# A change to a kernel

A Trainium2 kernel in raw Bass. Each change is traced through the code before it is run; then its result is given, and at the end why.

## The inputs

From the reference program:

~~~python
kernel_name = 'mk_vit_tower_postln_d2_tok_img768_r4_0d3096'
~~~

The reference program's inputs, by name, type and shape:

~~~text
x: float32 [64, 96, 96, 3]
L0_tok_W_proj: float32 [768, 192]
L0_tok_b_proj: float32 [192]
L0_tok_pos_table: float32 [36, 192]
L0_attn_W_Q: float32 [12, 192, 64]
L0_attn_b_Q: float32 [12, 64]
L0_attn_W_K: float32 [12, 192, 64]
L0_attn_b_K: float32 [12, 64]
L0_attn_W_V: float32 [12, 192, 64]
L0_attn_b_V: float32 [12, 64]
L0_attn_W_O: float32 [12, 64, 192]
L0_attn_b_O: float32 [192]
L0_ffn_gumbel_weights: float32 [3]
L0_ffn_n1l_g: float32 [192]
L0_ffn_n1l_b: float32 [192]
L0_ffn_n1s_g: float32 [192]
L0_ffn_n1s_b: float32 [192]
L0_ffn_w_qkv: float32 [192, 576]
L0_ffn_w_proj: float32 [192, 192]
L0_ffn_b_proj: float32 [192]
L0_ffn_n2l_g: float32 [192]
L0_ffn_n2l_b: float32 [192]
L0_ffn_n2s_g: float32 [192]
L0_ffn_n2s_b: float32 [192]
L0_ffn_w_fc1: float32 [192, 768]
L0_ffn_b_fc1: float32 [768]
L0_ffn_w_fc2: float32 [768, 192]
L0_ffn_b_fc2: float32 [192]
L1_attn_w_qkv: float32 [576, 192]
L1_attn_b_qkv: float32 [576]
L1_attn_w_proj: float32 [192, 192]
L1_attn_b_proj: float32 [192]
L1_ffn_router_w: float32 [192, 8]
L1_ffn_w_gate: float32 [8, 192, 192]
L1_ffn_w_up: float32 [8, 192, 192]
L1_ffn_w_down: float32 [8, 192, 192]
L1_ffn_ws_gate: float32 [192, 768]
L1_ffn_ws_up: float32 [192, 768]
L1_ffn_ws_down: float32 [768, 192]
L1_ffn_sg_w: float32 [192, 1]
L1_ffn_sg_b: float32 [1]
~~~

## The kernel

This version passes the check below. Parts that the changes do not touch are left out, as marked.

~~~python
from contextlib import ExitStack
import numpy as np
import concourse.bass as bass
import concourse.mybir as mybir
F32 = mybir.dt.float32
F32R = mybir.dt.float32r
U32 = mybir.dt.uint32
ALU = mybir.AluOpType
ACT = mybir.ActivationFunctionType
AX = mybir.AxisListType
P = 128
IMAGES, SIDE, PATCH = 64, 96, 16
SEQ = (SIDE // PATCH) ** 2
TOK = IMAGES * SEQ
D = 192
DB = D - P
PATCH_K = PATCH * PATCH * 3
HEADS = 12
# ... lines 19 to 23 left out
UNIT = 2 * SEQ
# ... lines 25 to 27 left out
WIDE = UNITS * UNIT
HB = HEADS // 2
MT = 128
# ... lines 31 to 34 left out
NT = TOK // P
RING = 9
QP = 64 + SEQ
# ... lines 38 to 65 left out
        last = nc.tensor.matmul(out, weights[:, cols], toks[:, :], start=(group == 0 and n == 0),
                                stop=(group == 2 and n == 2), skip_group_check=True)
# ... lines 68 to 109 left out
        emit(sp, [stage[0] for stage in stages])
# ... lines 111 to 125 left out
class FirstTokens:
    def __init__(self, nc, psum, ident, neg_half, rows_, x, banks, ready, norm=None, room=None):
        self.nc, self.ident, self.neg_half, self.rows, self.ready, self.norm = nc, ident, neg_half, rows_, ready, norm
# ... lines 129 to 139 left out
        self.mean_var = part(at + 18, 6).rearrange("p (t n) -> p t n", t=3)
        self.var, self.rstd = part(at + 24, 3), part(at + 27, 3)
    ROOM = 3 * D + 2 * MW + 30
    def statistics(self, dve, S):
# ... lines 144 to 148 left out
        for t in range(3):
            wait_apart(dve, S["next_stats_ready"], t + 1)
            self.nc.vector.bn_aggr(self.mean_var[:, t, :], self.stats[:, t, :]).then_inc(S["next_mean_ready"], 1)
# ... lines 152 to 179 left out
    def scale(self, act, S):
        pass
    def round(self, act, S):
# ... lines 183 to 191 left out
        nc.scalar.activation(self.a_hi, self.x_a, ACT.Copy).then_inc(S["next_rounded"], 1)
        nc.scalar.activation(self.b[0:DB, :], self.x_b, ACT.Copy).then_inc(S["next_rounded"], 1)
# ... lines 194 to 198 left out
class FirstGroupedTokens(FirstTokens):
    ROOM = 3 * D + 2 * MW + 30
    def __init__(self, nc, psum, ident, neg_half, rows_, x, banks, ready, norm, room):
        self.nc, self.ident, self.neg_half, self.rows, self.ready, self.norm = nc, ident, neg_half, rows_, ready, norm
# ... lines 203 to 208 left out
        self.mean_var = room[:, at + 18:at + 24].rearrange("p (t n) -> p t n", t=3)
        self.var, self.rstd = room[:, at + 24:at + 27], room[:, at + 27:at + 30]
# ... lines 211 to 217 left out
    def scale(self, act, S):
# ... lines 219 to 221 left out
        nc.scalar.activation(self.x_a, self.turned_a, ACT.Identity, bias=ba, scale=ga).then_inc(S["next_affine"], 1)
        nc.scalar.activation(self.x_b, self.turned_b, ACT.Identity, bias=bb, scale=gb).then_inc(S["next_affine"], 1)
    def round(self, act, S):
        nc, x = self.nc, self.x
        act.wait_ge(S["next_affine"], 2)
        nc.scalar.activation(x.first[0:DB, :], self.x_a[0:DB], ACT.Copy).then_inc(S["next_rounded"], 1)
        nc.scalar.activation(x.mid[DB:TILE, :], self.x_a[DB:TILE], ACT.Copy).then_inc(S["next_rounded"], 1)
        nc.scalar.activation(x.last_hi[:, :], self.x_b, ACT.Copy).then_inc(S["next_rounded"], 1)
        nc.scalar.activation(x.mid[0:32, :], self.x_a[DB:TILE], ACT.Copy).then_inc(S["next_rounded"], 1)
# ... lines 231 to 237 left out
def keep_going(nc, out, ident, constants, times):
    for _ in range(times):
        nc.tensor.matmul(out[:, 0:2 * D], ident[:, :], constants, start=True, stop=True)
def wide_stage(nc, kept, small, psum, ident, neg_half, name, rings, make_following, h_tok, w_q, w_k, w_v, w_o, bias, q_bias, k_bias, out_bias):
    groups, units = TOK // WIDE, TOK // UNIT
    per_group, chunks = units // groups, 6
    steps = units + 3
# ... lines 245 to 249 left out
    def ready_tiles(k):
        done = [min(units, max(0, j - 2)) * UNIT // P for j in (k - 1, k)]
        return list(range(done[0], done[1]))
# ... lines 253 to 261 left out
    with Sems(nc, name, kept) as S, ExitStack() as ctx:
        def sb(nm, shape, dt=F32):
            return ctx.enter_context(nc.sbuf_tensor(f"{name}_{nm}", shape, dt))
# ... lines 265 to 274 left out
        prob_t = [sb(f"prob_t{p}", [UNIT, HEADS, UNIT]) for p in range(2)]
        z_t = sb("z_t", [P, chunks, z_ring])
        stats, mean_var = sb("stats", [P, NT, 6]), sb("mean_var", [P, NT, 2])
        var_eps, rstd = sb("var_eps", [P, NT]), sb("rstd", [P, NT])
        def bank(b):
            return psum[:, b * BANK:(b + 1) * BANK]
# ... lines 281 to 288 left out
        def turned_ps(p):
# ... lines 290 to 297 left out
        last = per_group * (groups - 1)
# ... lines 299 to 310 left out
        def _(pool):
            def out_pow(t):
                pool.wait_ge(S["var_ready"], t + 1)
                nc.gpsimd.tensor_tensor(rstd[:, t:t + 1], var_eps[:, t:t + 1], neg_half[:, 0:1], ALU.pow
                                        ).then_inc(S["rstd_ready"], 1)
# ... lines 316 to 357 left out
        def _(pe):
# ... lines 359 to 459 left out
            for k in range(steps):
# ... lines 461 to 479 left out
                if k == units + 1:
                    pe.wait_ge(S["scores_taken"], units)
# ... lines 482 to 494 left out
        def _(act):
            def round_x(g):
# ... lines 497 to 499 left out
                nc.scalar.activation(a_hi[:, at], bank(0)[:, 0:n], ACT.Copy).then_inc(S["x_rounded"], 1)
                nc.scalar.activation(b_x[0:DB, at], bank(1)[0:DB, 0:n], ACT.Copy).then_inc(S["x_rounded"], 1)
            def copy_q(g, c):
                act.wait_ge(S["q_done"], chunks * g + c + 1)
                if g >= 2:
                    act.wait_ge(S["scores_done"], per_group * (g - 1))
                nc.scalar.activation(q[g % 2][:, c, 0:WIDE], q_bank(c), ACT.Identity,
                                     bias=q_bias[:, c:c + 1], scale=1 / 8).then_inc(S["q_copied"], 1)
            def copy_k_low(g, n):
                act.wait_ge(S["k_done"], chunks * g + n + 1)
                if g >= 2:
                    act.wait_ge(S["scores_done"], per_group * (g - 1))
                else:
                    act.wait_ge(S["keys_cleared"], g + 1)
                nc.scalar.activation(k_diag[g % 2][0:DB, n, 0, :], k_bank(n)[0:DB, :], ACT.Identity,
                                     bias=k_bias[0:DB, n:n + 1]).then_inc(S["k_low_copied"], 1)
# ... lines 516 to 573 left out
        def _(dve):
            def split_x(g):
# ... lines 576 to 578 left out
                nc.vector.tensor_tensor(a_lo[:, at], bank(0)[:, 0:n], a_hi[:, at].bitcast(F32), ALU.subtract)
                nc.vector.tensor_tensor(b_x[DB:P, at], bank(1)[0:DB, 0:n], b_x[0:DB, at].bitcast(F32), ALU.subtract
                                        ).then_inc(S["x_split"], 1)
            def copy_k_high(g, n):
                dve.wait_ge(S["k_done"], chunks * g + n + 1)
                if g >= 2:
                    dve.wait_ge(S["scores_done"], per_group * (g - 1))
# ... lines 586 to 589 left out
            def take_scores(k):
# ... lines 591 to 594 left out
                nc.vector.tensor_tensor(pr, scores_ps[0:QP], mask, ALU.add).then_inc(S["scores_taken"], 1)
# ... lines 596 to 599 left out
            def sum_up(k):
# ... lines 601 to 610 left out
                nc.vector.reciprocal(recip[k % 2][64:QP, :, 1], row_sum[64:QP, :]).then_inc(S["recip_ready"], 1)
            def add_residual(t):
# ... lines 613 to 619 left out
                nc.vector.bn_aggr(mean_var[:, t, :], stats[:, t, :]).then_inc(S["mean_ready"], 1)
                dve.wait_ge(S["mean_ready"], t + 1)
                nc.vector.tensor_scalar(var_eps[:, t:t + 1], mean_var[:, t, 1:2], EPS, None, ALU.add
                                        ).then_inc(S["var_ready"], 1)
            def post_norm(t):
                dve.wait_ge(S["rstd_ready"], t + 1)
                nc.vector.tensor_scalar(h_tok[:, t, :], h_tok[:, t, :], mean_var[:, t, 0:1], rstd[:, t:t + 1],
                                        ALU.subtract, ALU.mult).then_inc(S["y_ready"], 1)
# ... lines 628 to 630 left out
            for k in range(steps):
                g, j = k // per_group + 1, k % per_group
                if j == 0 and g < groups:
                    split_x(g)
                if 1 <= k <= units:
                    sum_up(k - 1)
                if k < units:
# ... lines 638 to 641 left out
                for t in ready_tiles(k - 1):
                    post_norm(t)
                for t in ready_tiles(k):
# ... lines 645 to 652 left out
            for t in ready_tiles(steps - 1):
                post_norm(t)
def narrow_stage(nc, S, ctx, psum, ident, neg_half, name, rings, following, h_tok, y_tok, w, out_ws, head_mask, qk_bias, k_bias_by_head,
                 bias_hk, norms, postnorm, side=None):
    groups, units = TOK // WIDE, TOK // UNIT
    per_group = units // groups
    steps = units + 3
# ... lines 660 to 665 left out
    def ready_tiles(k):
        done = [min(units, max(0, j - 2)) * UNIT // P for j in (k - 1, k)]
        return list(range(done[0], done[1]))
    last, first_tiles = per_group * (groups - 1), tiles_upto(0)
    def sb(nm, shape, dt=F32):
        return ctx.enter_context(nc.sbuf_tensor(f"{name}_{nm}", shape, dt))
# ... lines 672 to 678 left out
    prob = [sb(f"prob{p}", [QP, HEADS, SEQ]) for p in range(3)]
    row_max = [sb(f"row_max{p}", [QP, HEADS]) for p in range(2)]
    row_sum = sb("row_sum", [QP, HEADS])
    recip = [sb(f"recip{p}", [QP, HEADS]) for p in range(2)]
    prob_t = [sb(f"prob_t{p}", [3 * SEQ, 4, 2, SEQ]) for p in range(2)]
# ... lines 684 to 689 stand in the diff
        pre_stats, pre_mv = sb("pre_stats", [P, NT, 6]), sb("pre_mv", [P, NT, 2])
        pre_var, pre_rstd = sb("pre_var", [P, NT]), sb("pre_rstd", [P, NT])
    def bank(b):
        return psum[:, b * BANK:(b + 1) * BANK]
# ... lines 694 to 700 stand in the diff
        return slice((t * P) % z_ring, (t * P) % z_ring + P)
    def ring_span(ts):
        at = (ts[0] % RING) * P
# ... lines 704 to 707 left out
    def sync(sp):
        if side:
            side.load_step(sp, 0)
        def spread_values(g):
# ... lines 712 to 714 left out
            else:
                sp.wait_ge(S["mixed"], per_group * (g - 1))
# ... lines 717 to 724 left out
        if side:
            side.load_step(sp, 1)
        for k in range(steps):
            if k > last + 4:
                yield "tail"
            g, j = k // per_group + 1, k % per_group
            if g < groups and j == 3:
# ... lines 732 to 739 stand in the diff
        def pre_pow(g):
            ts = new_tiles(g)
            pool.wait_ge(S["pre_var_ready"], g)
            cols = slice(ts[0], ts[-1] + 1)
            nc.gpsimd.tensor_tensor(pre_rstd[:, cols], pre_var[:, cols], neg_half[:, 0:len(ts)], ALU.pow
                                    ).then_inc(S["pre_rstd_ready"], 1)
        def out_pow(t):
# ... lines 747 to 752 stand in the diff
            nc.gpsimd.tensor_tensor(pr, pr, recip[k % 2][:, :].rearrange("p (h a) -> p h a", a=1)
                                    .to_broadcast([QP, HEADS, SEQ]), ALU.mult
                                    ).then_inc(S["normalised"], 1)
        def shift(k):
            pool.wait_ge(S["max_done"], k + 1)
            pr = prob[k % 3][:, :, :]
            nc.gpsimd.tensor_tensor(pr, pr, row_max[k % 2][:, :].rearrange("p (h a) -> p h a", a=1)
                                    .to_broadcast([QP, HEADS, SEQ]), ALU.subtract
                                    ).then_inc(S["shifted"], 1)
# ... lines 762 to 767 stand in the diff
                pre_pow(1)
            nc.gpsimd.memset(values_bd[p][:, :, :], 0.0).then_inc(S["values_cleared"], 1)
            pool.wait_ge(S["values_cleared"], 2 * p + 1)
# ... lines 771 to 773 left out
        for k in range(steps):
            if k > last + 4:
                yield "tail"
            g, j = k // per_group, k % per_group
            if bias_hk is not None and k < units:
                shift(k)
            if 1 <= k <= units:
# ... lines 781 to 783 left out
            if side and j == 2 and g < side.steps:
                side.split_a(pool, g)
            if side and j == 3 and g < side.steps:
                side.split_b(pool, g)
            if postnorm:
                for t in ready_tiles(k):
# ... lines 790 to 792 left out
    def tensor(pe):
# ... lines 794 to 834 left out
        def scores(k):
            g, u = k // per_group, k % per_group
# ... lines 837 to 850 left out
                last = nc.tensor.matmul(ps[64 * a:64 * a + m, 1], q_b[g % 2][:, at:at + m],
                                        keys_b[g % 2][:, :, at:at + SEQ], start=True, stop=True)
            last.then_inc(S["scores_done"], 1)
        def turn(k):
# ... lines 855 to 864 stand in the diff
            g, u = k // per_group, k % per_group
            if u == 0:
                pe.wait_ge(S[f"values_ready{g % 2}"], 16 * 9 * (g // 2 + 1))
            pe.wait_ge(S["turned_copied"], k + 1)
# ... lines 869 to 871 left out
            for a in range(2):
                i = 2 * u + a
                v = values_bd[g % 2][:, 3 * (i % 3) + i // 3, :].rearrange("p (n m) -> p n m", n=4)
                for n in range(4):
                    r, m = 64 * (n % 2), 64 if k == 0 else 49
                    last = nc.tensor.matmul(ps[r:r + m, n // 2, a * SEQ:(a + 1) * SEQ], v[:, n, 0:m],
                                            prob_t[k % 2][:, n, a, :], start=True, stop=True)
            last.then_inc(S["mixed"], 1)
        def project_out(t):
# ... lines 881 to 883 left out
            w_o = out_ws[t * len(out_ws) // NT]
# ... lines 885 to 889 left out
        keep_going(nc, bank(2), ident, out_ws[0][:, 0:2, :], 2)
# ... lines 891 to 893 left out
        for k in range(steps):
            if k > last + 3:
                yield "tail"
            g, j = k // per_group + 1, k % per_group
            if k < units:
                scores(k)
            if postnorm and k >= units + 1:
                pe.wait_ge(S["scores_taken"], units)
                keep_going(nc, bank(2), ident, out_ws[0][:, 0:2, :], k - units)
            if k >= 3:
                mix(k - 3)
            if k == 1:
                keep_going(nc, bank(6), ident, out_ws[0][:, 0:2, :], 2)
            if g < groups:
                if j == 0:
# ... lines 909 to 917 left out
            if 2 <= k < units + 2:
                turn(k - 2)
            for t in ready_tiles(k):
                project_out(t)
            if k == last + 1:
                pe.wait_ge(S["v_copied"], 3 * groups)
                following.turn(pe, S)
        if postnorm:
            keep_going(nc, bank(2), ident, out_ws[0][:, 0:2, :], 2)
    def scalar(act):
        def round_x(g):
            ts = new_tiles(g)
            n, at = len(ts) * P, ring_span(ts)
            act.wait_ge(S["x_transposed"], g)
            if prenorm:
# ... lines 933 to 935 left out
                nc.scalar.activation(aff_a[:, 0:n], bank(0)[:, 0:n], ACT.Identity, bias=ba, scale=ga
                                     ).then_inc(S["x_affine"], 1)
                nc.scalar.activation(aff_b[:, 0:n], bank(1)[0:DB, 0:n], ACT.Identity, bias=bb, scale=gb
                                     ).then_inc(S["x_affine"], 1)
                act.wait_ge(S["x_affine"], 2 * g)
                nc.scalar.activation(a_hi[:, at], aff_a[:, 0:n], ACT.Copy).then_inc(S["x_rounded"], 1)
                nc.scalar.activation(b_x[0:DB, at], aff_b[:, 0:n], ACT.Copy).then_inc(S["x_rounded"], 1)
            else:
                nc.scalar.activation(a_hi[:, at], bank(0)[:, 0:n], ACT.Copy).then_inc(S["x_rounded"], 1)
                nc.scalar.activation(b_x[0:DB, at], bank(1)[0:DB, 0:n], ACT.Copy
                                     ).then_inc(S["x_rounded"], 1)
        def copy_q(g, c):
            act.wait_ge(S["qk_done"], 3 * g + c + 1)
            if g >= 2:
                act.wait_ge(S["scores_done"], per_group * (g - 1))
# ... lines 951 to 953 left out
            if qk_bias is None:
                ins = nc.scalar.activation(out[0:n, 0:WIDE], bank(0)[0:n, 0:WIDE], ACT.Copy, scale=0.25)
            else:
                ins = nc.scalar.activation(out[0:n, 0:WIDE], bank(0)[0:n, 0:WIDE], ACT.Identity,
                                           bias=qk_bias[0:n, c:c + 1], scale=0.25)
            ins.then_inc(S["q_a_copied" if c == 0 else "q_b_copied"], 1)
        def mask_keys_a(g, heads):
            act.wait_ge(S["qk_done"], 3 * g + 2)
            if g >= 2:
                act.wait_ge(S["scores_done"], per_group * (g - 1))
            for h in heads:
                out, mask = keys_a[g % 2][:, h, :], head_mask[:, h:h + 1]
                if qk_bias is None:
                    ins = nc.scalar.activation(out, bank(1)[:, 0:WIDE], ACT.Copy, scale=mask)
                else:
                    ins = nc.scalar.activation(out, bank(1)[:, 0:WIDE], ACT.Identity,
                                               bias=k_bias_by_head[:, h:h + 1], scale=mask)
                ins.then_inc(S["keys_a_made"], 1)
        def copy_v(g, n):
# ... lines 973 to 976 left out
            nc.scalar.activation(v_tok[0:m, :, n, :],
                                 bank((n + 1) % 2)[0:m, 0:D].rearrange("p (j e) -> p j e", j=3), ACT.Copy
# ... lines 979 to 981 left out
            nc.scalar.activation(prob[k % 3][:, :, :], prob[k % 3][:, :, :], ACT.Exp
                                 ).then_inc(S["exp_done"], 1)
        def copy_turned(k):
# ... lines 985 to 991 stand in the diff
            over = k * UNIT + UNIT - 1 - z_ring
            if over >= 0:
                act.wait_ge(S["out_done"], over // P + 1)
            at = (k * UNIT) % z_ring
            n = min(UNIT, z_ring - at)
            ins = nc.scalar.activation(z_t[:, :, at:at + n], z_ps[:, :, 0:n], ACT.Copy)
# ... lines 998 to 1003 stand in the diff
            copy_v(0, n)
        for k in range(steps):
            if k > last + 4:
                yield "tail"
            g, j = k // per_group + 1, k % per_group
            if 1 <= k <= units:
# ... lines 1010 to 1020 left out
                    for n in range(3):
                        copy_v(g, n)
            if side and j == 1 and g <= side.steps:
# ... lines 1024 to 1029 stand in the diff
                mask_keys_a(g, range(2, 4))
            if k == last + 1:
# ... lines 1032 to 1037 stand in the diff
            for t in ts:
                nc.vector.bn_stats(pre_stats[:, t, :], h_tok[:, t, :]).then_inc(S["pre_stats_ready"], 1)
            for t in ts:
                wait_apart(dve, S["pre_stats_ready"], t + 1 - first_tiles)
# ... lines 1042 to 1046 left out
        def pre_norm(g):
# ... lines 1048 to 1052 left out
            for t in ts:
                last = nc.vector.tensor_scalar(x_hat[:, t % RING, :], h_tok[:, t, :], pre_mv[:, t, 0:1],
                                               pre_rstd[:, t:t + 1], ALU.subtract, ALU.mult)
            last.then_inc(S["x_hat_ready"], 1)
        def split_x(g):
# ... lines 1058 to 1061 left out
            nc.vector.tensor_tensor(a_lo[:, at], a, a_hi[:, at].bitcast(F32), ALU.subtract)
            nc.vector.tensor_tensor(b_x[DB:P, at], b, b_x[0:DB, at].bitcast(F32), ALU.subtract
                                    ).then_inc(S["x_split"], 1)
        def spread_masked(out, keys, mask, bias):
            both = [keys.rearrange("p (a n) -> p a n", a=1).to_broadcast(list(out.shape)),
                    mask.rearrange("p (h a) -> p h a", a=1).to_broadcast(list(out.shape))]
            if bias is None:
                return nc.vector.tensor_tensor(out, both[0], both[1], ALU.mult)
            return nc.vector.scalar_tensor_tensor(out=out, in0=both[0], scalar=bias, in1=both[1],
                                                  op0=ALU.add, op1=ALU.mult)
# ... lines 1072 to 1075 left out
        def mask_keys_b(g):
            dve.wait_ge(S["qk_done"], 3 * g + 3)
            if g >= 2:
                dve.wait_ge(S["scores_done"], per_group * (g - 1))
# ... lines 1080 to 1083 left out
        def take_scores(k):
# ... lines 1085 to 1087 left out
            ps, pr, mx = scores_ps(k)[0:QP], prob[k % 3][:, :, :], row_max[k % 2][:, :]
# ... lines 1089 to 1096 left out
            else:
                nc.vector.tensor_reduce(mx.rearrange("p (s h) -> p s h", s=3), ps, axis=AX.X, op=ALU.max).then_inc(S["max_done"], 1)
                dve.wait_ge(S["max_done"], k + 1)
                ins = nc.vector.tensor_tensor(pr_sets, ps, mx.rearrange("p (s h a) -> p s h a", s=3, a=1)
                                              .to_broadcast([QP, 3, 4, SEQ]), ALU.subtract)
# ... lines 1102 to 1111 left out
        def add_residual(t):
            dve.wait_ge(S["out_done"], t + 1)
            ins = nc.vector.tensor_tensor(y_tok[:, t, :], out_ps, h_tok[:, t, :], ALU.add)
            ins.then_inc(S["attn_added"], 1)
            if not postnorm:
                return
            dve.wait_ge(S["attn_added"], t + 1)
            nc.vector.bn_stats(stats[:, t, :], y_tok[:, t, :]).then_inc(S["stats_ready"], 1)
            wait_apart(dve, S["stats_ready"], t + 1)
            nc.vector.bn_aggr(mean_var[:, t, :], stats[:, t, :]).then_inc(S["mean_ready"], 1)
# ... lines 1122 to 1132 stand in the diff
            pre_stat(1)
            pre_norm(1)
        for k in range(steps):
            if k > last + 4:
                yield "tail"
            g, j = k // per_group, k % per_group
            if k < units:
                take_scores(k)
            if 1 <= k <= units:
# ... lines 1142 to 1144 left out
            if j == 2 and g + 1 < groups:
                mask_keys_b(g + 1)
            if prenorm and g + 2 < groups:
                if j == 1:
# ... lines 1149 to 1156 stand in the diff
                following.statistics(dve, S)
            if k == last:
# ... lines 1159 to 1166 stand in the diff
    def sb(nm, shape, dt=F32):
        return ctx.enter_context(nc.sbuf_tensor(f"{name}_{nm}", shape, dt))
    w_dn_s = [sb(f"w_dn_s{n}", [P, HID // P, D // (n + 1)]) for n in range(3)]
# ... lines 1170 to 1193 left out
    pre_mv, mean_var = sb("pre_mv", [MT, 2, 3, 2]), sb("mean_var", [MT, 3, 2])
    pre_var, pre_rstd = sb("pre_var", [MT, 2, 3]), sb("pre_rstd", [MT, 2, 3])
    var_eps, rstd = sb("var_eps", [MT, 3]), sb("rstd", [MT, 3])
    def bank(b):
        return psum[:, b * BANK:(b + 1) * BANK]
# ... lines 1199 to 1207 left out
    def gpsimd(pool):
# ... lines 1209 to 1225 left out
        def out_pow(i, t):
            pool.wait_ge(S["var_ready"], 3 * i + t + 1)
            nc.gpsimd.tensor_tensor(rstd[:, t:t + 1], var_eps[:, t:t + 1], neg_half[:, 0:1], ALU.pow
                                    ).then_inc(S["rstd_ready"], 1)
# ... lines 1230 to 1250 left out
    def tensor(pe):
# ... lines 1252 to 1271 left out
        def up(j, of=range(HID // P)):
            for c in of:
                if j == 0 and c == 0:
                    pe.wait_ge(front["next_split"], 1)
                    pe.wait_ge(front["next_rounded"], 4)
                    side.split_done(pe, HID // D)
# ... lines 1278 to 1345 left out
    def scalar(act):
        def round_x(part, j):
            i = part * share + j
            act.wait_ge(S["x_affine"], 2 * i - 1)
            nc.scalar.activation(xs.first[0:DB, :], x_aff_a[0:DB, :], ACT.Copy).then_inc(S["x_rounded"], 1)
            nc.scalar.activation(xs.mid[DB:TILE, :], x_aff_a[DB:TILE, :], ACT.Copy).then_inc(S["x_rounded"], 1)
            nc.scalar.activation(xs.mid[0:32, :], x_aff_a[DB:TILE, :], ACT.Copy).then_inc(S["x_rounded"], 1)
            act.wait_ge(S["x_affine"], 2 * i)
            nc.scalar.activation(xs.last_hi[:, :], x_aff_b[:, :], ACT.Copy).then_inc(S["x_rounded"], 1)
        def gelu(part, j, of):
            for n in of:
                act.wait_ge(S["up_done"], before(part, j) + n + 1)
                c = chunk_of(n) if part == 1 else n
                nc.scalar.activation(hid_step(n), bank(n % 3)[:, 0:MW], ACT.Gelu,
                                     bias=b_up[:, c:c + 1]).then_inc(S["gelu_done"], 1)
# ... lines 1361 to 1371 left out
    def vector(dve):
# ... lines 1373 to 1391 left out
        def split_x(part, j):
# ... lines 1393 to 1401 left out
            nc.vector.tensor_tensor(xs.first[DB:P, :], x_aff_a[0:DB, :], xs.first[0:DB, :].bitcast(F32),
                                    ALU.subtract).then_inc(S["x_split"], 1)
            dve.wait_ge(S["x_rounded"], 4 * i - 2)
            nc.vector.tensor_tensor(xs.mid[32:DB, :], x_aff_a[DB:TILE, :], xs.mid[DB:TILE, :].bitcast(F32),
                                    ALU.subtract).then_inc(S["x_split"], 1)
            dve.wait_ge(S["x_rounded"], 4 * i)
            nc.vector.tensor_tensor(xs.last_lo[:, :], x_aff_b[:, :], xs.last_hi[:, :].bitcast(F32),
                                    ALU.subtract).then_inc(S["x_split"], 1)
        def add_residual(i, t):
# ... lines 1411 to 1419 left out
            nc.vector.bn_aggr(mean_var[:, t, :], stats[:, t, :]).then_inc(S["mean_ready"], 1)
# ... lines 1421 to 1423 left out
        def post_norm(i, t):
            dve.wait_ge(S["rstd_ready"], 3 * i + t + 1)
            nc.vector.tensor_scalar(h_tok[:, 3 * i + t, :], h_tok[:, 3 * i + t, :], mean_var[:, t, 0:1], rstd[:, t:t + 1],
                                    ALU.subtract, ALU.mult).then_inc(S["y_ready"], 1)
# ... lines 1428 to 1445 left out
        def scale_down():
            side.down_landed(dve)
            for n in range(3):
                nc.vector.tensor_scalar(w_dn_s[n][:, :, :], w_dn[:, :, 0:D // (n + 1)], g[:, n:n + 1], None,
                                        ALU.mult).then_inc(S["down_scaled"], 1)
# ... lines 1451 to 1463 left out
def moe_stage(nc, kept, psum, ident, neg_half, name, rings, h_rows, rows_2, dst, w_gu, w_router, sg_bias, w_dn_shared,
# ... lines 1465 to 1468 left out
    last = iters - 1
# ... lines 1470 to 1475 left out
    with Sems(nc, name, kept) as S, ExitStack() as ctx:
        def sb(nm, shape, dt=F32):
            return ctx.enter_context(nc.sbuf_tensor(f"{name}_{nm}", shape, dt))
# ... lines 1479 to 1490 left out
        both, earlier = sb("both", [P, NT + 1, EXPERTS]), sb("earlier", [P, NT + 1, EXPERTS])
        pre_tanh, tanh = sb("pre_tanh", [P, 2, NT]), sb("tanh", [P, 2, NT])
        plus, minus = sb("plus", [P, 2, NT]), sb("minus", [P, 2, NT])
# ... lines 1494 to 1512 left out
        stats, mean_var = picked[:, :, 0:6], picked[:, :, 6:8]
        var_eps, rstd = sb("var_eps", [P, NT]), sb("rstd", [P, NT])
        minus_mean, shift = slot_f[:, 0, :], slot_f[:, 1, :]
        def bank(b):
            return psum[:, b * BANK:(b + 1) * BANK]
# ... lines 1518 to 1529 left out
        def _(sp):
# ... lines 1531 to 1549 left out
            for k, i in enumerate(done_order[:-1]):
                sp.wait_ge(S["y_ready"], 3 * k + 3)
                sp.dma_start(dst(i), acc[:, 3 * i:3 * i + 3, :]).then_inc(S["y_stored"], 16)
            for t in range(3):
                n = 3 * done_order[-1] + t
                sp.wait_ge(S["y_ready"], 3 * (iters - 1) + t + 1)
                sp.dma_start(dst(done_order[-1])[:, t, :], acc[:, n, :]).then_inc(S["y_stored"], 16)
            sp.wait_ge(S["y_stored"], 16 * (iters + 2))
        @block.gpsimd
        def _(pool):
            def out_pow(i):
                now, k = slice(3 * i, 3 * i + 3), done_order.index(i)
                pool.wait_ge(S["var_ready"], 2 * k + 2)
                nc.gpsimd.tensor_tensor(rstd[:, now], var_eps[:, now], neg_half[:, :], ALU.pow
                                        ).then_inc(S["rstd_ready"], 1)
                pool.wait_ge(S["rstd_ready"], k + 1)
                nc.gpsimd.tensor_tensor(shift[:, now], minus_mean[:, now], rstd[:, now], ALU.mult
                                        ).then_inc(S["shift_ready"], 1)
# ... lines 1568 to 1767 left out
        def _(act):
            def round_x(i):
                act.wait_ge(S["x_transposed"], i)
                x, toks = x_of(i)
                nc.scalar.activation(x.a_hi[:, toks], bank(6)[:, 0:MW], ACT.Copy).then_inc(S["x_rounded"], 1)
                nc.scalar.activation(x.b[0:DB, toks], bank(7)[0:DB, 0:MW], ACT.Copy).then_inc(S["x_rounded"], 1)
            def copy_routed(i):
# ... lines 1775 to 1777 left out
                nc.scalar.activation(routed[i % 2][:, :], bank(5)[0:10, 0:MW], ACT.Copy).then_inc(S["routed_copied"], 1)
# ... lines 1779 to 1790 left out
            def round_rows(j):
# ... lines 1792 to 1795 left out
                nc.scalar.activation(t_hi[j % 3][:, :], ps[:, 0:P], ACT.Copy).then_inc(S["t_rounded"], 1)
                nc.scalar.activation(t_b[j % 3][0:DB, :], ps[0:DB, P:2 * P], ACT.Copy).then_inc(S["t_rounded"], 1)
# ... lines 1798 to 1802 left out
            def weigh_out(j):
# ... lines 1804 to 1806 left out
                nc.scalar.activation(out[j % out_ring][:, :], bank(4 + j % 2)[:, 0:D], ACT.Copy,
                                     scale=x_in[j % x_ring][:, D + 1:D + 2]).then_inc(S["out_ready"], 1)
            for i in range(iters):
# ... lines 1810 to 1814 left out
                nc.scalar.activation(rows_2[:, now, 0:D], h_rows[:, now, 0:D], ACT.Copy).then_inc(S["rows_copied"], 1)
            for i in range(1, ahead):
                silus(i)
            for i in range(ahead, iters):
                now = slice(3 * i, 3 * i + 3)
                nc.scalar.activation(acc[:, now, :], h_rows[:, now, 0:D], ACT.Copy).then_inc(S["residual_kept"], 1)
# ... lines 1821 to 1829 left out
            def normalise(i):
                act.wait_ge(S["shift_ready"], done_order.index(i) + 1)
                for t in range(3 * i, 3 * i + 3):
                    nc.scalar.activation(acc[:, t, :], acc[:, t, :], ACT.Identity, bias=shift[:, t:t + 1],
                                         scale=rstd[:, t:t + 1]).then_inc(S["y_ready"], 1)
# ... lines 1835 to 1838 left out
        def _(dve):
            def split_x(i):
# ... lines 1841 to 1844 left out
                nc.vector.tensor_tensor(x.b[DB:P, toks], bank(7)[0:DB, 0:MW], x.b[0:DB, toks].bitcast(F32),
                                        ALU.subtract).then_inc(S["x_split"], 1)
# ... lines 1847 to 1888 left out
            def place():
# ... lines 1890 to 1897 left out
                nc.vector.tensor_tensor(below[:, :, :], wide(tiles_of[:, :], EXPERTS, "outer"), upto_e[:, :, :],
                                        ALU.mult).then_inc(S["tiles_ready"], 1)
# ... lines 1900 to 1935 left out
            def multiply(i, c):
# ... lines 1937 to 1946 left out
                nc.vector.tensor_tensor(hid_of(i)[:, c, :], bank(2 * (c % 2) + 1)[:, 0:MW],
                                        silu[c % 2][:, :], ALU.mult).then_inc(S["hid_ready"], 1)
# ... lines 1949 to 1957 left out
            def split_rows(j):
# ... lines 1959 to 1961 left out
                nc.vector.tensor_tensor(t_b[j % 3][DB:P, :], ps[0:DB, P:2 * P], t_b[j % 3][0:DB, :].bitcast(F32),
                                        ALU.subtract).then_inc(S["t_split"], 1)
# ... lines 1964 to 1987 left out
            def finish(i):
# ... lines 1989 to 1995 left out
                for n, t in enumerate(range(3 * i, 3 * i + 3)):
                    wait_apart(dve, S["stats_ready"], 3 * k + n + 1)
                    nc.vector.bn_aggr(mean_var[:, t, :], stats[:, t, :]).then_inc(S["mean_ready"], 1)
# ... lines 1999 to 2085 left out
def embed_stage(nc, kept, following, psum, name, patches_t, tok_w, pos_rows, b_rows, h_tok, jobs, prepare):
    chunks, banks = PATCH_K // P, 6
    batches = [[0], [1]] + [[t, t + 1] for t in range(2, NT, 2)]
    with Sems(nc, name, kept) as S, ExitStack() as ctx:
        def sb(nm, shape, dt=F32):
            return ctx.enter_context(nc.sbuf_tensor(f"{name}_{nm}", shape, dt))
# ... lines 2092 to 2190 left out
class SideWeights:
    def __init__(self, nc, S, sb, name, parts, loads):
        self.nc, self.S, self.parts, self.loads, self.steps = nc, S, parts, loads, len(parts)
# ... lines 2194 to 2196 left out
        grouped = [n for w, _, _, n in parts if isinstance(w, GroupedWeights)]
        self.raw_mid = [sb(f"{name}_raw_mid{p}", [TILE, max(grouped)]) for p in range(2)] if grouped else None
    def rounded_upto(self, i):
# ... lines 2200 to 2208 stand in the diff
        eng.wait_ge(self.S["split"], 2 * steps)
    def load_step(self, sp, i):
        if i >= 2:
# ... lines 2212 to 2221 left out
    def round_step(self, act, i):
# ... lines 2223 to 2225 left out
        if self.is_grouped(i):
            nc.scalar.activation(w.mid[:, cols], self.raw_mid[i % 2][:, 0:n], ACT.Copy).then_inc(self.S["rounded"], 1)
            nc.scalar.activation(w.first_hi[:, cols], self.raw_a[i % 2][:, 0:n], ACT.Copy).then_inc(self.S["rounded"], 1)
            nc.scalar.activation(w.last_hi[:, cols], self.raw_b[i % 2][0:TILE, 0:n], ACT.Copy
                                 ).then_inc(self.S["rounded"], 1)
            return
        nc.scalar.activation(w.a_hi[:, cols], self.raw_a[i % 2][:, 0:n], ACT.Copy).then_inc(self.S["rounded"], 1)
        nc.scalar.activation(w.b_hi[:, cols], self.raw_b[i % 2][:, 0:n], ACT.Copy).then_inc(self.S["rounded"], 1)
    def split_a(self, pool, i):
        nc, (w, _, at, n) = self.nc, self.parts[i]
        cols = slice(at, at + n)
        if self.is_grouped(i):
            nc.gpsimd.memset(w.first_lo[:, cols].bitcast(F32), 0.0).then_inc(self.S["low_cleared"], 1)
            pool.wait_ge(self.S["rounded"], self.rounded_upto(i))
            nc.gpsimd.tensor_tensor(w.last_lo[:, cols], self.raw_b[i % 2][0:TILE, 0:n], w.last_hi[:, cols].bitcast(F32),
                                    ALU.subtract).then_inc(self.S["split"], 1)
# ... lines 2242 to 2244 left out
        nc.gpsimd.tensor_tensor(w.a_lo[:, cols], self.raw_a[i % 2][:, 0:n], w.a_hi[:, cols].bitcast(F32),
                                ALU.subtract).then_inc(self.S["split"], 1)
    def split_b(self, pool, i):
        nc, (w, _, at, n) = self.nc, self.parts[i]
        cols = slice(at, at + n)
        if self.is_grouped(i):
            low = slice(0, TILE - DB)
            nc.gpsimd.tensor_tensor(w.mid[low, cols], self.raw_mid[i % 2][low, 0:n], w.mid[low, cols].bitcast(F32),
                                    ALU.subtract)
            pool.wait_ge(self.S["low_cleared"], i + 1)
            nc.gpsimd.tensor_tensor(w.first_lo[0:DB, cols], self.raw_a[i % 2][0:DB, 0:n],
                                    w.first_hi[0:DB, cols].bitcast(F32), ALU.subtract).then_inc(self.S["split"], 1)
            return
        pool.wait_ge(self.S["low_cleared"], i + 1)
        nc.gpsimd.tensor_tensor(w.b_lo[0:DB, cols], self.raw_b[i % 2][0:DB, 0:n], w.b_hi[0:DB, cols].bitcast(F32),
                                ALU.subtract).then_inc(self.S["split"], 1)
PADS = 4
def build(nc, x, tok_w, tok_b, pos, wq1, wk1, wv1, w_qkv2, w_fc1, w_fc2, w_qkv3, columns_dram,
# ... lines 2263 to 2267 left out
    with top:
        def sb(nm, shape, dt=F32):
            return top.enter_context(nc.sbuf_tensor(nm, shape, dt))
        psum = top.enter_context(nc.psum_tensor("psum", [P, 8 * BANK], F32))
        ident = sb("ident", [P, P])
# ... lines 2273 to 2283 left out
        bias3 = sb("bias3", [QP, HEADS, SEQ])
# ... lines 2285 to 2290 left out
        with ExitStack() as early:
            def esb(nm, shape, dt=F32):
                return early.enter_context(nc.sbuf_tensor(nm, shape, dt))
# ... lines 2294 to 2298 left out
            def fsb(nm, shape, dt=F32):
                return first.enter_context(nc.sbuf_tensor(nm, shape, dt))
            w_o1 = fsb("w_o1", [P, 6, D])
            bias1 = fsb("bias1", [QP, SEQ])
# ... lines 2303 to 2308 left out
            def prepare(S, ssb):
                distance = ssb("distance", [QP, SEQ])
                distance_neg = ssb("distance_neg", [QP, SEQ])
                head_mask8 = ssb("head_mask8", [P, 8])
                loads = [(vectors[:, 0:3 * D + 4], rows(vectors_dram, P))]
                at = 0
                for t in (w_o1, w_o2, w_o3):
                    n = t.shape[1]
                    loads.append((t[:, :, :], w_out_dram.rearrange("c p n -> p c n")[:, at:at + n, :]))
# ... lines 2318 to 2332 left out
                def tensor(pe):
                    pe.wait_ge(S["small_loaded"], 16 * len(loads))
# ... lines 2335 to 2371 left out
                def vector(dve):
                    dve.wait_ge(S["small_loaded"], 16 * len(loads))
# ... lines 2374 to 2443 left out
        with ExitStack() as late:
# ... lines 2445 to 2448 left out
            loads = [(w_dn_shared[:, :, :], ws_down.rearrange("(c p) n -> p c n", p=P)),
                     (w_dn[:, :, 0, :], by_row[0:P]), (w_dn[0:DB, :, 1, :], by_row[P:D]),
                     (w_dn[DB:P, :, 1, :], by_row[P:D])]
            with Sems(nc, "attn3", late_kept) as S3, Sems(nc, "side3", late_kept) as S_side, ExitStack() as ctx:
                side = SideWeights(nc, S_side, lsb, "side3", [(w_gu, w_gu_dram, i * n, n) for i in range(TOK // WIDE)],
# ... lines 2454 to 2534 left out
~~~

## The check

Each version is built for the chip and then run in the instruction-level simulator with its race detector on. The run must end, and the outputs must be finite and agree with the reference within bounds. A version can fail by a data race, a semaphore race, a deadlock, NaN or inf, wrong values, a read of memory that it has not written, or a refusal by the build. The simulator fills memory that was never written with NaN and refuses most reads of bytes that still belong to an earlier tile.

## Change 1, to the kernel above

~~~diff
--- before.py
+++ after.py
@@ -684,6 +684,7 @@
     z_t = sb("z_t", [P, 2, z_ring])
     stats, mean_var = sb("stats", [P, NT, 6]), sb("mean_var", [P, NT, 2])
     var_eps, rstd = sb("var_eps", [P, NT]), sb("rstd", [P, NT])
+    mean_shift, minus = (sb(nm, [P, 2]) for nm in ("mean_shift", "minus"))
     if prenorm:
         x_hat = sb("x_hat", [P, RING, D])
         aff_a, aff_b = sb("aff_a", [P, 3 * P]), sb("aff_b", [DB, 3 * P])
@@ -694,7 +695,8 @@
     def scores_ps(k):
         two = psum[:, (2 + 2 * (k % 2)) * BANK:(4 + 2 * (k % 2)) * BANK]
         return two.rearrange("p (s n) -> p s n", s=4)[:, 0:3, 0:4 * SEQ].rearrange("p s (h n) -> p s h n", h=4)
-    turned_ps = bank(6).rearrange("p (g a n) -> p g a n", g=4, a=2)
+    def turned_bank(k):
+        return bank(6) if k < units - 2 else bank(3 + 2 * (k % 2))
     z_ps = bank(6)[:, 0:2 * UNIT].rearrange("p (c n) -> p c n", c=2)
     out_ps = bank(7)[:, 0:D]
     def z_cols(t):
@@ -732,8 +734,8 @@
                 spread_values(g)
             if side and j == 3 and g + 1 < side.steps:
                 side.load_step(sp, g + 1)
-            if side and k == per_group + 2:
-                side.load_down(sp)
+            if side and j == 3 and 2 <= g < 2 + len(side.loads):
+                side.load_down(sp, g - 2)
         if side:
             side.down_landed(sp)
     def gpsimd(pool):
@@ -747,6 +749,13 @@
             pool.wait_ge(S["var_ready"], t + 1)
             nc.gpsimd.tensor_tensor(rstd[:, t:t + 1], var_eps[:, t:t + 1], neg_half[:, 0:1], ALU.pow
                                     ).then_inc(S["rstd_ready"], 1)
+            pool.wait_ge(S["rstd_ready"], t + 1)
+            n = t % 2
+            nc.gpsimd.tensor_tensor(mean_shift[:, n:n + 1], mean_var[:, t, 0:1], rstd[:, t:t + 1], ALU.mult
+                                    ).then_inc(S["shift_scaled"], 1)
+            pool.wait_ge(S["shift_scaled"], t + 1)
+            nc.gpsimd.tensor_tensor(var_eps[:, t:t + 1], mean_shift[:, n:n + 1], minus[:, 0:1], ALU.mult
+                                    ).then_inc(S["shift_ready"], 1)
         def normalise(k):
             pool.wait_ge(S["recip_ready"], k + 1)
             pr = prob[k % 3][:, :, :]
@@ -762,6 +771,8 @@
         for p in range(2):
             nc.gpsimd.memset(q_a[p][:, WIDE:], 0.0).then_inc(S["pads_cleared"], 1)
             nc.gpsimd.memset(q_b[p][:, :], 0.0).then_inc(S["pads_cleared"], 1)
+        if postnorm:
+            nc.gpsimd.memset(minus[:, :], -1.0)
         def clear(p):
             nc.gpsimd.memset(keys_b[p][:, :, :], 0.0).then_inc(S["keys_b_cleared"], 1)
             if prenorm and p == 1:
@@ -855,10 +866,11 @@
             pe.wait_ge(S["normalised"], k + 1)
             if k >= 1:
                 pe.wait_ge(S["turned_copied"], k)
+            if 1 <= k < units - 2:
                 pe.wait_ge(S["z_copied"], k)
             flat = prob[k % 3][:, :, :].rearrange("p h n -> p (h n)")
             for n in range(4):
-                last = nc.tensor.transpose(bank(6)[0:3 * SEQ, n * P:n * P + QP],
+                last = nc.tensor.transpose(turned_bank(k)[0:3 * SEQ, n * P:n * P + QP],
                                            flat[:, n * 3 * SEQ:(n + 1) * 3 * SEQ], ident[0:QP, 0:QP])
             last.then_inc(S["turned"], 1)
         def mix(k):
@@ -985,7 +997,7 @@
             act.wait_ge(S["turned"], k + 1)
             if k >= 2:
                 act.wait_ge(S["mixed"], k - 1)
-            nc.scalar.activation(prob_t[k % 2][:, :, :, :], turned_ps[0:3 * SEQ, :, :, 0:SEQ], ACT.Copy
+            nc.scalar.activation(prob_t[k % 2][:, :, :, :], turned_bank(k).rearrange("p (g a n) -> p g a n", g=4, a=2)[0:3 * SEQ, :, :, 0:SEQ], ACT.Copy
                                  ).then_inc(S["turned_copied"], 1)
         def copy_z(k):
             act.wait_ge(S["mixed"], k + 1)
@@ -998,6 +1010,10 @@
             if n < UNIT:
                 ins = nc.scalar.activation(z_t[:, :, 0:UNIT - n], z_ps[:, :, n:UNIT], ACT.Copy)
             ins.then_inc(S["z_copied"], 1)
+        def post_norm(t):
+            act.wait_ge(S["shift_ready"], t + 1)
+            nc.scalar.activation(y_tok[:, t, :], y_tok[:, t, :], ACT.Identity, bias=var_eps[:, t:t + 1],
+                                 scale=rstd[:, t:t + 1]).then_inc(S["y_ready"], 1)
         copy_q(0, 0)
         copy_q(0, 2)
         for n in range(3):
@@ -1024,6 +1040,9 @@
                 side.round_step(act, g - 1)
             if 2 <= k < units + 2:
                 copy_turned(k - 2)
+            if postnorm:
+                for t in ready_tiles(k - 1):
+                    post_norm(t)
             if g < groups and j == 1:
                 mask_keys_a(g, range(2))
             if g < groups and j == 2:
@@ -1032,6 +1051,9 @@
                 following.scale(act, S)
             if k == last + 2:
                 following.round(act, S)
+        if postnorm:
+            for t in ready_tiles(steps - 1):
+                post_norm(t)
     def vector(dve):
         def pre_stat(g):
             ts = new_tiles(g)
@@ -1122,11 +1144,6 @@
             dve.wait_ge(S["mean_ready"], t + 1)
             nc.vector.tensor_scalar(var_eps[:, t:t + 1], mean_var[:, t, 1:2], EPS, None, ALU.add
                                     ).then_inc(S["var_ready"], 1)
-        def post_norm(t):
-            if postnorm:
-                dve.wait_ge(S["rstd_ready"], t + 1)
-                nc.vector.tensor_scalar(y_tok[:, t, :], y_tok[:, t, :], mean_var[:, t, 0:1], rstd[:, t:t + 1],
-                                        ALU.subtract, ALU.mult).then_inc(S["y_ready"], 1)
         mask_keys_a0()
         mask_keys_b(0)
         if prenorm:
@@ -1149,8 +1166,6 @@
                     pre_stat(g + 2)
                 if j == 2:
                     pre_norm(g + 2)
-            for t in ready_tiles(k - 1):
-                post_norm(t)
             for t in ready_tiles(k):
                 add_residual(t)
             if k == last - 1:
@@ -1159,8 +1174,6 @@
                 following.normalise(dve, S)
             if k == last + 3:
                 following.split(dve, S)
-        for t in ready_tiles(steps - 1):
-            post_norm(t)
     return sync, gpsimd, tensor, scalar, vector
 def mlp_stage(nc, S, ctx, front, side, psum, ident, neg_half, name, xs, after, h_tok, x_tok, n_iter, w_up, b_up, w_dn, g, b_dn, b_dn_s,
               norm_large, norm_small, sorted_rows, pads_written):
@@ -2200,9 +2213,9 @@
         return sum(3 if self.is_grouped(n) else 2 for n in range(i + 1))
     def is_grouped(self, i):
         return isinstance(self.parts[i][0], GroupedWeights)
-    def load_down(self, sp):
-        for dst, src in self.loads:
-            sp.dma_start(dst, src).then_inc(self.S["down_loaded"], 16)
+    def load_down(self, sp, n):
+        dst, src = self.loads[n]
+        sp.dma_start(dst, src).then_inc(self.S["down_loaded"], 16)
     def down_landed(self, eng):
         eng.wait_ge(self.S["down_loaded"], 16 * len(self.loads))
     def split_done(self, eng, steps):
~~~

### Trace

1. Hunks in order.
- Narrow stage: new SBUF `mean_shift`, `minus`, each [P, 2].
- `turned_ps` (bank 6) becomes `turned_bank(k)`: bank 6, or bank 3 or 5 for the last two units.
- Sync: `load_down` issues one DMA per call at j == 3, from g == 2.
- Pool `out_pow`: two more `tensor_tensor`; semaphores `shift_scaled`, `shift_ready`; `var_eps` reused for the shift.
- Pool: `memset(minus, -1.0)` if postnorm.
- PE `turn`: the `z_copied` wait applies only for `1 <= k < units - 2`; the destination is `turned_bank(k)`.
- ACT `copy_turned`: source is `turned_bank(k)`.
- ACT: new `post_norm(t)`, called at step k for `ready_tiles(k - 1)` and once after the loop.
- DVE: `post_norm` and its two call sites removed, with the `rstd_ready` wait.
- `SideWeights.load_down(sp, n)`.

2. Numbers. SEQ = 36, TOK = 2304, NT = 18, UNIT = 72, units = 32. The aligned j == 3 steps and `2 * u + a` images fit per_group = 4, WIDE = 288, groups = 8; the exact UNITS line is left out. Then steps = 35 and last = 28.

3. Banks for `turned_bank`. Units 0..29 use bank 6, unit 30 uses bank 3, unit 31 uses bank 5. `scores_ps(30)` covers banks 2 and 3, and `scores_ps(31)` covers banks 4 and 5. Can `turn(30)` overwrite scores not yet read? It waits `S["normalised"] >= 31`, which comes after recip, exp and the DVE instructions that read scores 30. No scores(32) exists. At PE step 32 DVE may still read scores 31, but those are in banks 4 and 5, not 3. `turn(31)` waits `normalised >= 32`, after the scores 31 read. Both bank reuses are ordered.

4. `keep_going` at k >= 33 and at the end writes bank 2 only, columns 0:384. Banks 3 and 5 are not touched. `following.turn` at step 29 waits `v_copied`, which points at banks 0 and 1; its bank argument is left out.

5. Dropped `z_copied` wait. `mix(30)` writes z_ps in bank 6 at step 33. Formerly `turn(30)` waited `z_copied >= 30` before it. Does anything now order `copy_z(29)` before `mix(30)`? `mix(30)` still has `pe.wait_ge(S["turned_copied"], k + 1)`, here 31, incremented by ACT `copy_turned(30)`. The ACT order of the two copies is in lines left out, but it can be derived: in the old code `copy_turned(30)` waited `turned >= 31`, whose transposes waited `z_copied >= 30`, an increment made by ACT's `copy_z(29)`. Had that call come after `copy_turned(30)`, ACT would have waited for itself. So `copy_z(29)` is issued first. The Trainium skill states that the ScalarE queue is strict FIFO, and the copy's increment comes at its completion; the kernel relies on the same property where only the last instruction of a run increments. Thus 31 implies z 29 was read. The same argument gives `copy_z(30)` before `copy_turned(31)` and covers `mix(31)`.

6. Could bank 6 be shared unsafely at the switch? `turn(29)` still waits `z_copied >= 29`. `mix(29)` waits `turned_copied >= 30`. `mix(30)` needs no turned data out of bank 6, since turned 30 is in bank 3. Closed by the same `turned_copied` line.

7. Contents. The transposes write rows 0:108, columns n*128 .. n*128+99, in bank 3 or 5. `copy_turned` reads rows 0:108, columns 0..35 and 64..99 of each 128. Everything read was just written. z_ps rows 49..63 are not written by mix after k = 0; they still hold data from earlier units in bank 6, written and finite as before.

8. Tail overlap. PE yields "tail" at k = 32, so the MLP stage may interleave with `turn(30)` and `turn(31)`. MLP `up` writes `bank(n % 3)`, banks 0..2, clear of 3 and 5. Where MLP's down product lands and how soon after a yield it is emitted are left out; this stays open and unguessed.

9. `out_pow(t)`. It waits `var_ready >= t + 1`. DVE's `var_eps` write comes after its `mean_ready` wait, so `mean_var[:, t, 0:1]` is final too. Pow writes rstd, then `pool.wait_ge(S["rstd_ready"], t + 1)`; the product mean*rstd increments `shift_scaled`; after waiting t + 1 the multiply by -1 goes into `var_eps[:, t]`. Does that overwrite race with the pow's read of the same column? The pow completed by the rstd wait. The DVE write is ordered by `var_ready`. Closed.

10. `mean_shift` has two columns. Tile 2 rewrites column 0, read by tile 0's last multiply. Before that, Pool waits `rstd_ready >= 3`, an increment of a later Pool instruction on the same partitions, so each Q7 core has finished its part of tile 0.

11. `minus` memset carries no increment. The skill warns about Pool instructions reading partitions another core wrote; here memset and multiply both cover P partitions column-wise, so every core reads its own 16. Afterwards `pool.wait_ge(S["values_cleared"], 2 * p + 1)` waits on a later Pool memset, before any `out_pow`. The first read finds -1.0.

12. ACT `post_norm(t)`: Identity with scale = rstd, bias = -mean*rstd gives (y - mean)*rstd, the former formula. Operands are SBUF [P, 1] fp32, legal. `shift_ready >= t + 1` implies rstd done, and through `var_ready` the residual write and the `bn_stats` read of y_tok are done, so the in-place write is free of DVE. DVE does not write that `var_eps` column again.

13. Deadlock of the moved work. Step k on ACT needs tiles of step k - 1: PE `project_out`, DVE `add_residual`, Pool `out_pow`, all at step k - 1. Those queues ahead need exp, z copies and turned copies of ACT steps up to k - 1. For k = 4, ready_tiles(3) is 0 -> 72//128 = 0, empty; at k = 5, ready_tiles(4) = {0}, and tile 0 is projected at PE step 4. Last: ready_tiles(34) runs from 31*72//128 = 17 to 18, so tile 17, handled after the loop. All 18 `y_ready` increments occur. No cycle appears.

14. Removed DVE work took only the `rstd_ready` wait. Any reader of y_tok that leaned on DVE order would be in `following`, whose `ready` argument is left out; it is passed a readiness condition, and the PE, a foreign engine even before, needed one.

15. `load_down`: g = k // 4 + 1, so with four loads k = 7, 11, 15, 19. Up to seven would fit by k = 31. `down_landed` waits `16 * len(self.loads)`, the full total, so sharing one semaphore is harmless. Destinations are written later than before, which cannot precede their old free point. No other printed caller uses the old signature.

16. Weighing. No printed line yields a fault. The riskiest new access is `mix(30)` into bank 6 without the `z_copied` wait of `turn(30)`, closed by `pe.wait_ge(S["turned_copied"], k + 1)` and ACT order. What remains is a possible overlap of MLP's hidden banks with 3 and 5 in the tail. The forecast is a pass.

Verdict before the run: it passes the check (chance of passing: 77 in 100).

### Result

The version passed the check. It also gave the right result on a Trainium2 chip.

## Why change 1 passed

A near version failed with a data race:

~~~text
PsumBankConflict: PSUM bank conflict (core 0): Activation READ(psum) and the earlier PE WRITE(psum) both use PSUM bank 2, partitions 0-31, and nothing orders them: the earlier instruction is PE instruction #2974 and engine Activation is only synchronized with PE instructions through #2968.
Prior Instruction I-6523 :  PE Matmult out=[dt.float32@psum_set+1024:[[4096, 128], [1, 384]]] in=[dt.float32r@mlp_x_last_hi_set:[[384, 96], [1, 384]], dt.float32r@w_up2_last_lo_set+256:[[768, 96], [1, 128]]] start_tensor_calc=False stop_tensor_calc=True tile_size=(128, 128) tile_position=(0, 0)  update:S[mlp_up_done]++1
[cut]
~~~

From that version to this one:

~~~diff
--- before.py
+++ after.py
@@ -697,5 +697,5 @@
         return two.rearrange("p (s n) -> p s n", s=4)[:, 0:3, 0:4 * SEQ].rearrange("p s (h n) -> p s h n", h=4)
     def turned_bank(k):
-        return bank(6) if k < units - 2 else bank(2 + 2 * (k % 2))
+        return bank(6) if k < units - 2 else bank(3 + 2 * (k % 2))
     z_ps = bank(6)[:, 0:2 * UNIT].rearrange("p (c n) -> p c n", c=2)
     out_ps = bank(7)[:, 0:D]
@@ -912,5 +912,5 @@
             if postnorm and k >= units + 1:
                 pe.wait_ge(S["scores_taken"], units)
-                keep_going(nc, bank(3), ident, out_ws[0][:, 0:2, :], k - units)
+                keep_going(nc, bank(2), ident, out_ws[0][:, 0:2, :], k - units)
             if k >= 3:
                 mix(k - 3)
@@ -936,5 +936,5 @@
                 following.turn(pe, S)
         if postnorm:
-            keep_going(nc, bank(3), ident, out_ws[0][:, 0:2, :], 2)
+            keep_going(nc, bank(2), ident, out_ws[0][:, 0:2, :], 2)
     def scalar(act):
         def round_x(g):
~~~

The easiest place to break was the new home of the last two transposes. `bank(3 + 2 * (k % 2))` puts unit 30 in bank 3 and unit 31 in bank 5. PE yields "tail" from k = 32, so MLP work can be interleaved with those steps. `gelu` reads `bank(n % 3)`, so the `up` results lie in banks 0 to 2, away from 3 and 5.

The near version had `bank(2 + 2 * (k % 2))`, which gives bank 2 for unit 30. Its message names a PE write at `psum_set+1024`, which is 2 x 512 fp32 or bank 2, with `mlp_up_done`, against an unordered Activation read of bank 2. The read is likely `copy_turned(30)`; its instruction is cut.

Bank 2 also serves `keep_going` in the postnorm stage. At step 33 that call is issued before `mix(30)` waits `turned_copied` at 31, so it must stay off unit 30's bank. With transposes in bank 3, it must not use bank 3.

The deciding rule comes from message and skill alike: two engines on one PSUM bank and quadrant need an order. Scores 30 and 31 have left banks 3 and 5 by then, through `normalised`.

The trace in hindsight. The forecast was right. Step 8 decided it, with banks 0 to 2 against 3 and 5; step 4 kept `keep_going` in bank 2 apart. Step 16 ranks `mix(30)` in bank 6 as riskiest, while the near run broke at the bank choice that step 8 treats. Recounted: last = 28, steps = 35, loads at k = 7, 11, 15, 19, `ready_tiles(34)` = {17}. Step 5 derives the ACT call order, whose lines are left out, from the old waits, step 14 rests on an unseen `ready` argument, and step 8 left MLP's down banks open. The result settles the open bank overlap in step 8, the ordering in step 5 and the readers in step 14; the chip run gave the right values too.

To carry over. When a PSUM buffer moves to another bank near a stage's end, list every bank that the interleaved next stage and any filler matmuls write, and require either a different bank or quadrant, or an order between the engines.
